# A change to a kernel

A Trainium2 kernel in raw Bass. Each change is traced through the code before it is run; then its result is given, and at the end why.

## The inputs

From the reference program:

~~~python
kernel_name = 'mk_xattn_seq_d2_seqx_r2_630cf9'
~~~

The reference program's inputs, by name, type and shape:

~~~text
x: float32 [32, 224, 512]
ctx_512: float32 [32, 750, 256]
L0_xattn_Wq: float32 [512, 512]
L0_xattn_bq: float32 [512]
L0_xattn_Wk: float32 [256, 512]
L0_xattn_bk: float32 [512]
L0_xattn_Wv: float32 [256, 512]
L0_xattn_bv: float32 [512]
L0_xattn_gamma: float32 [512]
L0_xattn_beta: float32 [512]
L1_xattn_Wq: float32 [512, 512]
L1_xattn_bq: float32 [512]
L1_xattn_Wk: float32 [256, 512]
L1_xattn_bk: float32 [512]
L1_xattn_Wv: float32 [256, 512]
L1_xattn_bv: float32 [512]
L1_xattn_gamma: float32 [512]
L1_xattn_beta: float32 [512]
~~~

## The kernel

This version passes the check below. Parts that the changes do not touch are left out, as marked.

~~~python
from contextlib import ExitStack
import concourse.bass as bass
from concourse import mybir
ALU = mybir.AluOpType
ACT = mybir.ActivationFunctionType
F32 = mybir.dt.float32
F32R = mybir.dt.float32r
LAYERS = 2
EPS = 1e-6
LOOP_TURNS = 2
LOOP_UNITS = 2 * LOOP_TURNS
R_HALF = 1
UNIT_GAP = 3
FIRST = -2
SOLO = (1, 3)
LO = 3
def make_schedule(batches):
    last = 2 * (batches - 1) + UNIT_GAP
    def exists(u):
        return 0 <= u <= last and u not in (1, last - 1)
    def count(u):
        return sum(exists(v) for v in range(max(u, -1) + 1))
    class Unit:
        def __init__(self, u, j=None):
            self.u, self.j = u, j
            self.layer = u % 2
            self.batch0 = (u - UNIT_GAP * self.layer) // 2
            self.par = u % 2
            self.par4 = u % 4
            self.slot = self.batch0 % 2
        def at(self, d):
            return Unit(self.u + d, self.j)
        @property
        def first(self):
            return self.j is None and self.batch0 == 0
        @property
        def real(self):
            return self.j is not None or exists(self.u)
        def n(self, d=0, m=1, add=0):
            if self.j is None:
                return m * count(self.u + d) + add
            return self.j * (LOOP_UNITS * m) + (m * (self.u + d) + add)
        def past(self, d):
            return self.j is not None or count(self.u + d) > 0
        def pair0(self):
            n = self.u if self.j is not None else count(self.u)
            return (n - 1) % 2
        def later(self, b):
            return self.j is not None or self.batch0 > b
        def batch(self, m=1, add=0):
            b = m * self.batch0 + add
            return b if self.j is None else self.j * (2 * m) + b
        def turns(self, m=1, add=0):
            b = m * (self.batch0 // 2 + 1) + add
            return b if self.j is None else self.j * m + b
    hi = (batches - 4) // LOOP_TURNS
    return Unit, (LO, hi, batches, last)
def build_xattn(nc, x, ctx, weights, out):
    B, T, E = x.shape
    _, M, L = ctx.shape
    P = 128
    TP, TH = T // 2, 2
    MC = 6
    MP = M // MC
    EC, LC = E // P, L // P
    HALF = MC // 2
    SCALE = float(E) ** -0.5
    assert TP <= P and MP <= P and MP * MC == M and TH * TP == T
    Unit, (LO, HI, END, LAST) = make_schedule(B)
    PIECES, RB = 4, 32
    XC, CC = T // RB, -(-M // RB)
    CFULL, CREST = M // RB, M % RB
    PC = CC // PIECES * RB
    with ExitStack() as stack:
        def sb(name, shape, dt=F32):
            return stack.enter_context(nc.sbuf_tensor(name, shape, dt))
        def bank(name):
            return stack.enter_context(nc.psum_tensor(name, [P, 512], F32))
        def sem(name):
            return stack.enter_context(nc.semaphore(name))
# ... lines 81 to 87 left out
        bv_row = sb("bv_row", [P, LAYERS, E])
        gamma_row = sb("gamma_row", [P, LAYERS, E])
        beta_row = sb("beta_row", [P, LAYERS, E])
        bq_col = sb("bq_col", [P, LAYERS, EC])
        bk_col = sb("bk_col", [P, LAYERS, EC])
        bq_sum = sb("bq_sum", [P, EC])
        ident = sb("ident", [P, P])
        ones = sb("ones", [P, 2])
        minus_half = sb("minus_half", [P, TH])
        x0 = sb("x0", [P, 2, TH, E])
        x1 = sb("x1", [P, 2, TH, E])
        y_out = sb("y_out", [P, 2, TH, E])
        raw = sb("raw", [P, 2, MC, L])
        Wq_next = sb("Wq_next", [P, EC, E])
        Wk_next = sb("Wk_next", [P, LC, E])
        Wv_next = sb("Wv_next", [P, LC, E])
        xb = sb("xb", [P, EC, XC, RB])
        cb = sb("cb", [P, LC, CC, RB])
        cT_hi = sb("cT_hi", [P, 2, LC, M], F32R)
# ... lines 107 to 117 left out
        probs = sb("probs", [P, 4, MC, T])
        psum3 = sb("psum3", [P, HALF, T])
        psum_all = sb("psum_all", [P, T])
        oT_hi = sb("oT_hi", [P, LC, T], F32R)
        oT_lo = sb("oT_lo", [P, LC, T], F32R)
        y = sb("y", [P, 2, TH, E])
        z = sb("z", [P, LAYERS, TH, E])
        bn = sb("bn", [P, 2, TH, 6])
        mv = sb("mv", [P, 2, TH, 2])
        ve = sb("ve", [P, 2, TH])
        rstd = sb("rstd", [P, 2, TH])
        nmr = sb("nmr", [P, 2, TH])
        Wq_raw = [y[:, :, :, :].rearrange("p a h e -> p (a h) e"), Wq_next[:, :, :]]
        WqT = y_out[:, :, :, :].rearrange("p a h e -> p (a h) e")
        Wk_raw = [x1[:, 0, :, :], Wk_next[:, :, :]]
        Wv_raw = [x1[:, 1, :, :], Wv_next[:, :, :]]
        WkT = probs[:, 1, :, :].rearrange("p c t -> p (c t)")[:, 0:EC * (L + 1)].rearrange("p (f l) -> p f l", f=EC)
        score_bank = [bank("score_bank0"), bank("score_bank1")]
        t_bank = [bank("t_bank0"), bank("t_bank1")]
        oq_bank = [bank("oq_bank0"), bank("oq_bank1")]
        pv_bank = [bank("pv_bank0"), bank("pv_bank1")]
        r_psum = oq_bank[R_HALF][0:TP, T:T + TH]
        consts_ready = sem("consts_ready")
        cb_cleared = sem("cb_cleared")
        q_loaded = [[sem("q_loaded00"), sem("q_loaded01")], [sem("q_loaded10"), sem("q_loaded11")]]
# ... lines 143 to 192 left out
        resid_done = sem("resid_done")
        pv_ready = sem("pv_ready")
        y_done = sem("y_done")
        bn_done = sem("bn_done")
        mv_done = sem("mv_done")
        ve_done = sem("ve_done")
# ... lines 199 to 201 left out
        zg_done = sem("zg_done")
# ... lines 203 to 205 left out
        last_probs_done = sem("last_probs_done")
        last_psum_done = sem("last_psum_done")
        last_r_ready = sem("last_r_ready")
        front_r_ready = sem("front_r_ready")
        front_psum_done = sem("front_psum_done")
        front_zg_done = sem("front_zg_done")
        front_ln_done = sem("front_ln_done")
        solo_probs_done = sem("solo_probs_done")
        last_zg_done = sem("last_zg_done")
        last_ln_done = sem("last_ln_done")
        wait_alone = sem("wait_alone")
        block = stack.enter_context(nc.Block())
        def turns(eng, turn, first=FIRST):
            for i in range(first, LOOP_TURNS * LO):
                turn(i, None)
            with eng.Fori(LO, HI) as j:
                for s in range(LOOP_TURNS):
                    turn(s, j)
            for i in range(LOOP_TURNS * HI, END):
                turn(i, None)
        def units(i, j):
            return (lambda d: Unit(2 * (i + d), j)), (lambda d: Unit(2 * (i + d) + 1, j))
        def turn_bank(u, g):
            return t_bank[0] if u.j is None and u.batch0 == 1 and g == 1 else t_bank[1]
        def turned_x(u, g):
            return turn_bank(u, g)[:, 0:2 * T].rearrange("p (e t) -> p e t", e=2)
        def turned_ctx(u, g):
            return turn_bank(u, g)[:, 0:LC * PC].rearrange("p (l m) -> p l m", l=LC)
        def piece(g):
            return slice(g * PC, min((g + 1) * PC, M))
        XB_DMAS, CB_DMAS = P // RB, P // RB * (LC + 1)
        PIECES_OF_PAIR = [-(-2 * (p + 1) * MP // PC) for p in range(HALF)]
        PAIRS_OF_PIECE = [(min((g + 1) * PC, M) - 1) // (2 * MP) + 1 for g in range(PIECES)]
        def x_in(u, h):
            return z[0:TP, 0, h, :] if u.layer else x0[0:TP, u.slot, h, :]
        last_unit, unit_in_front = Unit(LAST), Unit(LAST - 2)
        a30, a31, b29 = Unit(LAST - 5), Unit(LAST - 3), Unit(LAST - 4)
        def is_last(u):
            return u.j is None and u.u == LAST
        def is_in_front(u):
            return u.j is None and u.u == LAST - 2
        front_r = t_bank[1][0:TP, 0:TH]
        last_r = t_bank[1][0:TP, TH:2 * TH]
        def wait_last_probs(eng, c):
            if c in SOLO:
                eng.wait_ge(solo_probs_done, SOLO.index(c) + 1)
            else:
                eng.wait_ge(last_probs_done, c + 1 - sum(1 for k in SOLO if k < c))
        weight_bank = [score_bank + pv_bank + score_bank, pv_bank + [score_bank[1], score_bank[0]] + t_bank]
        fold_bank = [score_bank + pv_bank, [score_bank[1], score_bank[0]] + pv_bank]
        bq_bank, bk_bank = [t_bank[0], pv_bank[1]], [t_bank[1], pv_bank[0]]
        first_ctx_bank = oq_bank + [t_bank[0]]
        FIRST_PIECE = 2 * MP
# ... lines 259 to 261 left out
        def first_x(g):
            return t_bank[g][:, 0:2 * T].rearrange("p (e t) -> p e t", e=2)
        def first_ctx(p):
            return first_ctx_bank[p][:, 0:LC * FIRST_PIECE].rearrange("p (l m) -> p l m", l=LC)
        def first_cols(p):
            return slice(p * FIRST_PIECE, (p + 1) * FIRST_PIECE)
        @block.sync
        def _(sp):
            def load_q(l):
                W = weights[l]
                Wq = W["Wq"].rearrange("(c p) f -> p c f", p=P)
                for half in range(2):
                    cols = slice(half * E // 2, (half + 1) * E // 2)
                    sp.dma_start(Wq_raw[l][:, :, cols], Wq[:, :, cols]).then_inc(q_loaded[l][half], 16)
            def load_k(l):
                W = weights[l]
                sp.dma_start(Wk_raw[l], W["Wk"].rearrange("(c p) f -> p c f", p=P)).then_inc(k_loaded[l], 16)
            def load_v(l):
                sp.dma_start(Wv_raw[l], weights[l]["Wv"].rearrange("(c p) e -> p c e", p=P)).then_inc(v_loaded[l], 16)
            def load_rows(l):
                W = weights[l]
                sp.dma_start(bv_row[:, l, :], W["bv"].partition_broadcast(P)).then_inc(rows_loaded[l], 16)
                sp.dma_start(gamma_row[:, l, :], W["gamma"].partition_broadcast(P)).then_inc(rows_loaded[l], 16)
                sp.dma_start(beta_row[:, l, :], W["beta"].partition_broadcast(P)).then_inc(rows_loaded[l], 16)
            def load_x(u):
                if not u.real:
                    return
                if u.past(-4):
                    sp.wait_ge(resid_done, u.n(-4, 2))
                    sp.sem_inc(wait_alone, 1)
                sp.dma_start(x0[0:TP, u.slot], x[u.batch()].rearrange("(h p) e -> p h e", h=TH)).then_inc(x_loaded[u.slot], 16)
            def load_xb(u):
                if not u.real:
                    return
                if u.later(1):
                    sp.wait_ge(x_turned, u.batch(2))
                    sp.sem_inc(wait_alone, 1)
                blocks = x[u.batch()].rearrange("(c r) (k b s) -> b r k c s", r=RB, k=EC, s=RB)
                for b in range(P // RB):
                    sp.dma_start(xb[b * RB:(b + 1) * RB, :, :, :], blocks[b]).then_inc(xb_loaded, 16)
# ... lines 302 to 314 left out
            def load_ctx(u, l):
                if not u.real:
                    return
                if u.past(-4):
                    sp.wait_ge(o_ready, u.n(-1, 2, l - 1))
                    sp.sem_inc(wait_alone, 1)
                cols = slice(l * P, (l + 1) * P)
                src = ctx[u.batch()].rearrange("(c p) l -> p c l", c=MC)
                sp.dma_start(raw[0:MP, u.slot, :, cols], src[:, :, cols]).then_inc(raw_loaded[u.slot][l], 16)
            def store(u):
                if not u.real:
# ... lines 326 to 339 left out
            def load_first_ctx():
                src = ctx[0].rearrange("(c p) l -> p c l", c=MC)
                for half in range(2):
                    of = slice(half * HALF, (half + 1) * HALF)
                    sp.dma_start(raw[0:MP, 0, of, :], src[:, of, :]).then_inc(raw_loaded[0][half], 16)
# ... lines 345 to 359 left out
            def turn(i, j):
                a, b = units(i, j)
                if a(+0).later(1):
                    load_cb(a(+0))
                if a(+1).later(1):
                    load_xb(a(+1))
                if a(+1).later(1):
                    load_x(a(+1))
                if a(+0).later(1):
                    load_ctx(a(+0), 0)
                    load_ctx(a(+0), 1)
                store(b(-2))
# ... lines 372 to 417 left out
            def spread_bq(l):
                if l:
                    pe.wait_ge(bq_done, EC)
                    pe.wait_ge(A_lo_done, EC * LAYERS)
                else:
                    pe.wait_ge(b_loaded[0], 16 * 2)
                of = bq_sum if l else bq_col[:, 0, :]
                for f in range(EC):
                    ins = nc.tensor.transpose(bq_bank[l][:, f * P:(f + 1) * P], of[:, f:f + 1].to_broadcast([P, P]), ident[:, :])
                ins.then_inc(b_spread, 1)
            def spread_bk(l):
                pe.wait_ge(b_loaded[l], 16 * 2)
                if l:
                    pe.wait_ge(w_done, LAYERS)
                for f in range(EC):
                    ins = nc.tensor.transpose(bk_bank[l][:, f * P:(f + 1) * P], bk_col[:, l, f:f + 1].to_broadcast([P, P]), ident[:, :])
                ins.then_inc(b_spread, 1)
# ... lines 435 to 448 left out
            def fold_w(l):
                pe.wait_ge(A_lo_done, EC * (l + 1))
                b = fold_bank[l][2]
                for e in range(EC):
                    ins = nc.tensor.transpose(b[:, e * P:(e + 1) * P], w_col[:, e:e + 1].to_broadcast([P, P]), ident[:, :])
                ins.then_inc(w_ready, 1)
# ... lines 455 to 683 left out
            def turn(i, j):
                a, b = units(i, j)
                score_product(a(+0), 0)
                o_product(b(-1), 1)
                transpose_x(b(+0), 0)
                score_product(a(+0), 1)
                score_product(a(+0), 2)
                transpose_x(b(+0), 1)
                pv_product(b(-1), 0)
                q_product(b(+0), 0)
                pv_product(b(-1), 1)
                q_product(b(+0), 1)
                o_product(a(+0), 0)
                spread_d(b(+0))
                score_product(b(+0), 0)
                score_product(b(+0), 1)
                o_product(a(+0), 1)
                score_product(b(+0), 2)
                q_product(a(+1), 0)
                pv_product(a(+0), 0)
                spread_d(a(+1))
                pv_product(a(+0), 1)
                q_product(a(+1), 1)
                o_product(b(+0), 0)
# ... lines 708 to 723 left out
        def _(act):
            for l in range(LAYERS):
                W = weights[l]
# ... lines 727 to 730 left out
            def load_rows(first):
                W = weights[0]
                if first:
                    act.dma_start(gamma_row[:, 0, :], W["gamma"].partition_broadcast(P)).then_inc(rows_loaded[0], 16)
                    act.dma_start(beta_row[:, 0, :], W["beta"].partition_broadcast(P)).then_inc(rows_loaded[0], 16)
                else:
                    act.dma_start(bv_row[:, 0, :], W["bv"].partition_broadcast(P)).then_inc(bv_loaded, 16)
            def WkT_out(l):
                if l:
                    act.wait_ge(w_ready, l)
                act.wait_ge(b_loaded[l], 16 * 2)
                act.activation(WkT[:, :, L:L + 1], bk_col[:, l, :].unsqueeze(2), ACT.Identity).then_inc(WkT_done, 1)
                for g in range(2):
                    b = weight_bank[l][EC + g]
                    act.wait_ge(wT_ready, 6 * l + EC + g + 1)
                    act.activation(WkT[:, 2 * g:2 * g + 2, 0:L], b[:, :].rearrange("p (f l) -> p f l", f=2),
                                   ACT.Identity).then_inc(WkT_done, 1)
            def A_hi_part(l, e):
                act.wait_ge(A_ready, EC * l + e + 1)
                act.activation(A_hi[:, l, e, :], fold_bank[l][e][:, 0:L], ACT.Identity).then_inc(A_hi_done, 1)
            def Wv_hi_part(l):
                act.wait_ge(v_loaded[l], 16)
                act.activation(Wv_hi[:, l, :, :], Wv_raw[l], ACT.Identity).then_inc(Wv_hi_done, 1)
            def take_w(l):
                act.wait_ge(w_ready, l + 1)
                act.activation(w_row[:, l, :], fold_bank[l][2][:, 0:E], ACT.Identity).then_inc(w_done, 1)
            def first_ctxT_hi(p):
                act.wait_ge(ctx_turned, PIECES_OF_PAIR[p])
                act.activation(cT_hi[:, 0, :, first_cols(p)], first_ctx(p), ACT.Identity).then_inc(ctxT_hi_done, first_pieces[p])
            def ctxT_hi(u, g):
                if u.layer or not u.real:
                    return
                act.wait_ge(ctx_turned, u.batch(PIECES, g + 1))
                if u.j is not None or u.batch0 >= 2:
                    act.wait_ge(s_ready, u.n(-1, 3, PAIRS_OF_PIECE[g] - 3))
                cols = piece(g)
                act.activation(cT_hi[:, u.slot, :, cols], turned_ctx(u, g)[:, :, 0:cols.stop - cols.start],
                               ACT.Identity).then_inc(ctxT_hi_done, 1)
            def xT_hi_part(u, g):
                if not u.real:
                    return
                if u.layer:
                    act.wait_ge(xT_ready, u.batch(2, g + 1))
                    src = t_bank[0][:, 0:2 * T].rearrange("p (e t) -> p e t", e=2)
                else:
                    act.wait_ge(x_turned, u.batch(2, g + 1))
                    src = first_x(g) if u.first else turned_x(u, g)
                if u.past(-2) and g == 0:
                    act.wait_ge(q_ready, u.n(-2, 2))
                act.activation(xT_hi[:, u.par, 2 * g:2 * g + 2, :], src, ACT.Identity).then_inc(xT_hi_done, 1)
            def d_out(u):
                if not u.real:
                    return
                act.wait_ge(d_ready, u.n())
                if u.past(-1):
                    act.wait_ge(smax_done, u.n(-1, 6))
                act.activation(d_row[:, :], t_bank[0][:, 0:T], ACT.Identity).then_inc(d_done, 1)
            def q_hi(u, l):
                if not u.real:
                    return
                act.wait_ge(q_ready, u.n(m=2, add=l - 1))
                if u.past(-1) and l == 0:
                    act.wait_ge(s_ready, u.n(-1, 3))
                if u.first:
                    act.wait_ge(c_done, (LC + 1) * u.layer + l + 1)
                act.activation(qT_hi[:, l, :], oq_bank[l][:, 0:T], ACT.Identity,
                               bias=c_col[:, u.layer, l:l + 1]).then_inc(qT_hi_done, 1)
            def exps(u, half):
                if not u.real or is_last(u):
                    return
                act.wait_ge(smax_done, u.n(m=6, add=HALF * (half + 1) - 6))
                for c in range(HALF * half, HALF * (half + 1)):
                    ins = act.activation(probs[0:MP, u.par4, c, :], probs[0:MP, u.par4, c, :], ACT.Exp,
                                         bias=neg_max[0:MP, u.par4, c:c + 1], scale=-1.0, accum_out=ssum[0:MP, u.par4, c:c + 1])
                ins.then_inc(exp_done, 1)
            def last_exp(u, c):
                act.wait_ge(smax_done, u.n(m=6, add=c + 1 - 6))
                act.activation(probs[0:MP, u.par4, c, :], probs[0:MP, u.par4, c, :], ACT.Exp,
                               bias=neg_max[0:MP, u.par4, c:c + 1], scale=-1.0,
                               accum_out=ssum[0:MP, u.par4, c:c + 1]).then_inc(last_exp_done, 1)
            def last_normalise(u, c):
                act.wait_ge(last_rsum_done, c + 1)
                act.activation(probs[0:MP, u.par4, c, :], probs[0:MP, u.par4, c, :], ACT.Identity,
                               scale=rsum[0:MP, u.par4, c:c + 1]).then_inc(solo_probs_done, 1)
            def normalise(u, half):
                if not u.real or is_last(u):
                    return
                act.wait_ge(rsum_done, u.n(m=2, add=half - 1))
                for c in range(HALF * half, HALF * (half + 1)):
                    ins = act.activation(probs[0:MP, u.par4, c, :], probs[0:MP, u.par4, c, :], ACT.Identity,
                                         scale=rsum[0:MP, u.par4, c:c + 1])
                ins.then_inc(probs_done, 1)
            def o_hi(u, l, at_end=False):
                if not u.real or is_last(u) != at_end:
                    return
                act.wait_ge(o_ready, u.n(m=2, add=l - 1))
                if u.past(-1) and l == 0:
                    act.wait_ge(pv_ready, u.n(-1, 2))
                act.activation(oT_hi[:, l, :], oq_bank[l][:, 0:T], ACT.Identity).then_inc(oT_hi_done, 1)
            def standardise(u, h):
                if not u.real:
                    return
                act.wait_ge(nmr_done, u.n(m=2, add=h - 1))
                if u.past(-2):
                    act.wait_ge(zg_done, u.n(-2, 2, h - 1))
                    if u.layer == 0:
                        act.wait_ge(xT_ready, u.batch(2))
                        act.wait_ge(dot_done, u.n(1, 2))
                act.activation(z[0:TP, u.layer, h, :], y[0:TP, u.par, h, :], ACT.Identity, bias=nmr[0:TP, u.par, h:h + 1],
                               scale=rstd[0:TP, u.par, h:h + 1]).then_inc(z_done, 1)
            def turn(i, j):
                a, b = units(i, j)
                ctxT_hi(a(-1), 2)
                d_out(a(-1))
                standardise(a(-2), 0)
                standardise(a(-2), 1)
                ctxT_hi(a(-1), 3)
                o_hi(b(-2), 1)
                xT_hi_part(b(-1), 0)
                exps(a(-1), 0)
                xT_hi_part(b(-1), 1)
                xT_hi_part(a(+0), 0)
                exps(a(-1), 1)
                q_hi(b(-1), 0)
                normalise(a(-1), 0)
                normalise(a(-1), 1)
                q_hi(b(-1), 1)
                xT_hi_part(a(+0), 1)
                o_hi(a(-1), 0)
                d_out(b(-1))
                exps(b(-1), 0)
                o_hi(a(-1), 1)
                standardise(b(-2), 0)
                standardise(b(-2), 1)
                ctxT_hi(a(+0), 0)
                q_hi(a(+0), 0)
                normalise(b(-1), 0)
                exps(b(-1), 1)
                normalise(b(-1), 1)
                q_hi(a(+0), 1)
                ctxT_hi(a(+0), 1)
                o_hi(b(-1), 0)
# ... lines 873 to 957 left out
            exps(v, 1)
            normalise(v, 1)
            o_hi(v, 0)
            standardise(a31, 0)
            standardise(a31, 1)
            o_hi(v, 1)
            xT_hi_part(u, 0)
            xT_hi_part(u, 1)
            q_hi(u, 0)
            q_hi(u, 1)
            d_out(u)
            last_exp(u, 0)
            last_exp(u, 1)
            last_exp(u, 2)
            last_normalise(u, 1)
            last_exp(u, 3)
            last_exp(u, 4)
            last_normalise(u, 3)
            last_exp(u, 5)
            o_hi(u, 0, True)
            o_hi(u, 1, True)
        @block.vector
        def _(dve):
            def WqT_out(l, part):
                if l and part == 0:
                    dve.wait_ge(w_ready, l)
                    dve.wait_ge(rows_loaded[0], 16 * 2)
                    dve.wait_ge(b_loaded[1], 16 * 2)
                dve.wait_ge(wT_ready, 6 * l + part + 1)
                b = weight_bank[l][part]
                if l:
                    dve.tensor_tensor(WqT[:, part, :], b[:, :], gamma_row[:, 0, :], ALU.mult).then_inc(WqT_done, 1)
                else:
                    dve.tensor_copy(WqT[:, part, :], b[:, :]).then_inc(WqT_done, 1)
            def sum_beta(part):
                if part:
                    dve.wait_ge(bq_done, part)
                b = weight_bank[1][part]
                dve.tensor_tensor_reduce(z[:, 1, 0, :], b[:, :], beta_row[:, 0, :], 1.0, bq_col[:, 1, part:part + 1],
                                         ALU.mult, ALU.add, bq_sum[:, part:part + 1]).then_inc(bq_done, 1)
            def fold_c(l, c):
# ... lines 999 to 1005 left out
                if l:
                    dve.wait_ge(dot_done, 2 * TH)
                if c < LC:
                    of = Wk_raw[l][:, c, :]
# ... lines 1010 to 1015 left out
            def A_lo_part(l, e):
                if l and e == 0:
                    dve.wait_ge(w_ready, l)
                b = fold_bank[l][e]
                dve.wait_ge(A_hi_done, EC * l + e + 1)
                dve.tensor_tensor(A_lo[:, l, e, :], b[:, 0:L], A_hi[:, l, e, :].bitcast(F32), ALU.subtract)
                dve.tensor_copy(w_col[:, e:e + 1], b[:, L:L + 1]).then_inc(A_lo_done, 1)
            def take_w(l):
                dve.wait_ge(w_ready, l + 1)
                dve.tensor_copy(w_row[:, l, :], fold_bank[l][2][:, 0:E]).then_inc(w_done, 1)
            def Wv_lo_part(l):
                dve.wait_ge(Wv_hi_done, l + 1)
                dve.tensor_tensor(Wv_lo[:, l, :, :], Wv_raw[l], Wv_hi[:, l, :, :].bitcast(F32), ALU.subtract).then_inc(Wv_lo_done, 1)
            def first_ctxT_lo(p):
                dve.wait_ge(ctxT_hi_done, PIECES_OF_PAIR[p])
                dve.tensor_tensor(cT_lo[:, 0, :, first_cols(p)], first_ctx(p),
                                  cT_hi[:, 0, :, first_cols(p)].bitcast(F32), ALU.subtract).then_inc(ctxT_lo_done, first_pieces[p])
# ... lines 1033 to 1061 left out
            def ctxT_lo(u, g):
                if u.layer or not u.real:
                    return
                dve.wait_ge(ctxT_hi_done, u.batch(PIECES, g + 1))
                cols = piece(g)
                dve.tensor_tensor(cT_lo[:, u.slot, :, cols], turned_ctx(u, g)[:, :, 0:cols.stop - cols.start],
                                  cT_hi[:, u.slot, :, cols].bitcast(F32), ALU.subtract).then_inc(ctxT_lo_done, 1)
            def xT_lo_part(u, g):
                if not u.real:
                    return
                dve.wait_ge(xT_hi_done, u.n(m=2, add=g - 1))
                src = t_bank[0][:, 0:2 * T].rearrange("p (e t) -> p e t", e=2) if u.layer else (first_x(g) if u.first else turned_x(u, g))
                dve.tensor_tensor(xT_lo[:, u.par, 2 * g:2 * g + 2, :], src,
                                  xT_hi[:, u.par, 2 * g:2 * g + 2, :].bitcast(F32), ALU.subtract).then_inc(xT_lo_done, 1)
            def dot(u, h):
                if not u.real:
                    return
                if h == 0:
                    if u.first:
                        dve.wait_ge(w_done, u.layer + 1)
                        dve.wait_ge(c_done, (LC + 1) * (u.layer + 1))
                    if u.layer == 0:
                        dve.wait_ge(x_loaded[u.slot], u.turns(16))
                    else:
                        dve.wait_ge(z_done, u.n(-UNIT_GAP, 2))
                    if u.past(-1):
                        dve.wait_ge(d_ready, u.n(-1))
                if u.past(-1) or h:
                    dve.wait_ge(dot_done, u.n(m=2, add=h - 2))
                dve.tensor_tensor_reduce(dot_junk[0:TP, :], x_in(u, h), w_row[0:TP, u.layer, :], 1.0,
                                         c_col[0:TP, u.layer, LC:LC + 1], ALU.mult, ALU.add,
                                         d_col[0:TP, h:h + 1]).then_inc(dot_done, 1)
            def q_lo(u, l):
                if not u.real:
                    return
                if u.first:
                    dve.wait_ge(c_done, (LC + 1) * u.layer + l + 1)
                dve.wait_ge(qT_hi_done, u.n(m=2, add=l - 1))
                dve.scalar_tensor_tensor(out=qT_lo[:, l, :], in0=oq_bank[l][:, 0:T],
                                         scalar=c_col[:, u.layer, l:l + 1], in1=qT_hi[:, l, :].bitcast(F32),
                                         op0=ALU.add, op1=ALU.subtract).then_inc(qT_lo_done, 1)
            def score_max(u, c, at_end=False):
                if not u.real or is_last(u) != at_end:
                    return
                if c == 0:
                    dve.wait_ge(d_done, u.n())
                    if u.past(-4):
                        dve.wait_ge(o_ready, u.n(-4, 2))
                        dve.wait_ge(psum_done, u.n(-4))
                if c % 2 == 0:
                    dve.wait_ge(s_ready, u.n(m=3, add=c // 2 - 2))
                    dve.sem_inc(wait_alone, 1)
                b = score_bank[(u.pair0() + c // 2) % 2]
                dve.tensor_tensor_reduce(probs[0:MP, u.par4, c, :], b[0:MP, (c % 2) * T:(c % 2 + 1) * T], d_row[0:MP, :], -SCALE,
                                         3.4e38, ALU.add, ALU.min, neg_max[0:MP, u.par4, c:c + 1]).then_inc(smax_done, 1)
            def last_invert(u, c):
                dve.wait_ge(last_exp_done, c + 1)
                dve.reciprocal(rsum[0:MP, u.par4, c:c + 1], ssum[0:MP, u.par4, c:c + 1]).then_inc(last_rsum_done, 1)
            def last_normalise(u, c):
                last_invert(u, c)
                dve.wait_ge(last_rsum_done, c + 1)
                dve.tensor_scalar(probs[0:MP, u.par4, c, :], probs[0:MP, u.par4, c, :], rsum[0:MP, u.par4, c:c + 1], None,
                                  ALU.mult).then_inc(last_probs_done, 1)
            def invert_sum(u, half):
                if not u.real or is_last(u):
                    return
                cols = slice(HALF * half, HALF * (half + 1))
                dve.wait_ge(exp_done, u.n(m=2, add=half - 1))
                dve.reciprocal(rsum[0:MP, u.par4, cols], ssum[0:MP, u.par4, cols]).then_inc(rsum_done, 1)
            def o_lo(u, l, at_end=False):
                if not u.real or is_last(u) != at_end:
                    return
                dve.wait_ge(oT_hi_done, u.n(m=2, add=l - 1))
                dve.tensor_tensor(oT_lo[:, l, :], oq_bank[l][:, 0:T], oT_hi[:, l, :].bitcast(F32),
                                  ALU.subtract).then_inc(oT_lo_done, 1)
            def residual(u, h, at_end=False):
                if not u.real or is_last(u) != at_end:
                    return
                if h == 0:
                    if at_end:
                        dve.wait_ge(last_r_ready, 1)
                    elif is_in_front(u):
                        dve.wait_ge(front_r_ready, 1)
                    else:
                        dve.wait_ge(oT_hi_done, u.n(m=2, add=R_HALF - 1))
                    if u.first and u.layer:
                        dve.wait_ge(rows_loaded[1], 16 * 3)
                    elif u.first:
                        dve.wait_ge(bv_loaded, 16)
                if at_end:
                    dve.wait_ge(front_zg_done, h + 1)
                elif u.past(-2):
                    dve.wait_ge(z_done, u.n(-2, 2, h - 1))
                if u.layer and h == 0:
                    dve.wait_ge(ln_done, u.n(-UNIT_GAP, 2))
                dve.scalar_tensor_tensor(out=y[0:TP, u.par, h, :], in0=bv_row[0:TP, u.layer, :], scalar=(last_r if at_end else front_r if is_in_front(u) else r_psum)[:, h:h + 1],
                                         in1=(x0, x1)[u.layer][0:TP, u.slot, h, :],
                                         op0=ALU.mult, op1=ALU.add).then_inc(resid_done, 1)
            def add_pv(u, h, at_end=False):
                if not u.real or is_last(u) != at_end:
                    return
                dve.wait_ge(pv_ready, u.n(m=2, add=h - 1))
                dve.wait_ge(resid_done, u.n(m=2, add=h - 1))
                dve.tensor_tensor(y[0:TP, u.par, h, :], pv_bank[h][0:TP, :], y[0:TP, u.par, h, :], ALU.add).then_inc(y_done, 1)
            def half_moments(u, h, at_end=False):
                if not u.real or is_last(u) != at_end:
                    return
                dve.wait_ge(y_done, u.n(m=2, add=h - 1))
                dve.bn_stats(bn[0:TP, u.par, h, :], y[0:TP, u.par, h, :]).then_inc(bn_done, 1)
            def moments(u, h, at_end=False):
                if not u.real or is_last(u) != at_end:
                    return
                dve.wait_ge(bn_done, u.n(m=2, add=h - 1))
                dve.sem_inc(wait_alone, 1)
                dve.bn_aggr(mv[0:TP, u.par, h, :], bn[0:TP, u.par, h, :]).then_inc(mv_done, 1)
            def last_add_eps(u, h):
                dve.wait_ge(mv_done, u.n(m=2, add=h - 1))
                dve.tensor_scalar(ve[0:TP, u.par, h:h + 1], mv[0:TP, u.par, h, 1:2], EPS, None, ALU.add).then_inc(ve_done, 1)
            def add_eps(u):
                if not u.real or is_last(u):
                    return
                dve.wait_ge(mv_done, u.n(m=2))
                dve.tensor_scalar(ve[0:TP, u.par, :], mv[0:TP, u.par, :, 1], EPS, None, ALU.add).then_inc(ve_done, 1)
            def shift(u, h):
                if not u.real:
                    return
                dve.wait_ge(rstd_done, u.n())
                dve.tensor_scalar(nmr[0:TP, u.par, h:h + 1], mv[0:TP, u.par, h, 0:1], rstd[0:TP, u.par, h:h + 1], -1.0,
                                  ALU.mult, ALU.mult).then_inc(nmr_done, 1)
            def centre(u, h, done):
                if h == 0:
                    dve.wait_ge(stored[u.slot], u.turns(16, -16))
                dve.scalar_tensor_tensor(out=y_out[0:TP, u.slot, h, :], in0=y[0:TP, u.par, h, :], scalar=mv[0:TP, u.par, h, 0:1],
                                         in1=gamma_row[0:TP, u.layer, :], op0=ALU.subtract, op1=ALU.mult).then_inc(done, 1)
            def scale(u, h, centred, done):
                dve.wait_ge(rstd_done, u.n(add=h if is_last(u) else 0))
                dve.wait_ge(centred, h + 1)
                o = y_out[0:TP, u.slot, h, :]
                dve.scalar_tensor_tensor(out=o, in0=o, scalar=rstd[0:TP, u.par, h:h + 1],
                                         in1=beta_row[0:TP, u.layer, :], op0=ALU.mult, op1=ALU.add).then_inc(done, 1)
            def last_centre(u, h):
                centre(u, h, last_zg_done)
            def last_scale(u, h):
                scale(u, h, last_zg_done, last_ln_done)
            def front_centre(u, h):
                centre(u, h, front_zg_done)
            def front_scale(u, h):
                scale(u, h, front_zg_done, front_ln_done)
            def turn(i, j):
                a, b = units(i, j)
                shift(b(-2), 0)
                score_max(b(-1), 2)
                shift(b(-2), 1)
                dot(a(+0), 0)
                dot(a(+0), 1)
# ... lines 1217 to 1382 left out
            add_eps(a31)
            shift(a31, 0)
            shift(a31, 1)
            o_lo(v, 0)
            o_lo(v, 1)
            xT_lo_part(u, 0)
            residual(v, 0)
            residual(v, 1)
            xT_lo_part(u, 1)
            dot(u, 0)
            dot(u, 1)
            add_pv(v, 0)
            q_lo(u, 0)
            half_moments(v, 0)
            q_lo(u, 1)
            add_pv(v, 1)
            half_moments(v, 1)
            moments(v, 0)
            moments(v, 1)
            add_eps(v)
            score_max(u, 0, True)
            score_max(u, 1, True)
            score_max(u, 2, True)
            last_normalise(u, 0)
            score_max(u, 3, True)
            last_invert(u, 1)
            front_centre(v, 0)
            last_normalise(u, 2)
            score_max(u, 4, True)
            score_max(u, 5, True)
            last_invert(u, 3)
            front_scale(v, 0)
            last_normalise(u, 4)
            last_normalise(u, 5)
            front_centre(v, 1)
            front_scale(v, 1)
            o_lo(u, 0, True)
            o_lo(u, 1, True)
            residual(u, 0, True)
            residual(u, 1, True)
            add_pv(u, 0, True)
            half_moments(u, 0, True)
            moments(u, 0, True)
            last_add_eps(u, 0)
            add_pv(u, 1, True)
            half_moments(u, 1, True)
            moments(u, 1, True)
            last_add_eps(u, 1)
            last_centre(u, 0)
            last_scale(u, 0)
            last_centre(u, 1)
            last_scale(u, 1)
        @block.gpsimd
        def _(pool):
            pool.memset(ident[:, :], 0.0).then_inc(consts_ready, 1)
            pool.memset(ones[:, :], 1.0).then_inc(consts_ready, 1)
            pool.memset(minus_half[:, :], -0.5).then_inc(consts_ready, 1)
            pool.memset(cb[:, :, CFULL, :], 0.0).then_inc(cb_cleared, 1)
            pool.wait_ge(consts_ready, 3)
            pool.affine_select(out=ident[:, :], in_=ident[:, :], compare_op=ALU.not_equal, fill=1.0, base=0,
                               pattern=[[-1, P]], channel_multiplier=1).then_inc(consts_ready, 1)
            pool.wait_ge(consts_ready, 4)
            def first_sum_probs():
                halves = [(probs[0:MP, 0, 0, :], 1), (psum3[0:MP, 0, :], 2), (psum3[0:MP, 0, :], 3), (psum3[0:MP, 0, :], 4),
                          (psum3[0:MP, 0, :], 5)]
                for k, (of, c) in enumerate(halves):
                    if c in (1, HALF):
                        pool.wait_ge(probs_done, 1 + c // HALF)
                    if k:
                        pool.wait_ge(first_psum_done, k)
                    if c == MC - 1:
                        pool.tensor_tensor(psum_all[0:MP, :], of, probs[0:MP, 0, c, :], ALU.add).then_inc(psum_done, 1)
                    else:
                        pool.tensor_tensor(psum3[0:MP, 0, :], of, probs[0:MP, 0, c, :], ALU.add).then_inc(first_psum_done, 1)
            def sum_thirds(u):
                if not u.real or u.first and u.layer == 0:
                    return
                pool.wait_ge(probs_done, u.n(m=2))
                pool.tensor_tensor(psum3[0:MP, :, :], probs[0:MP, u.par4, 0:HALF, :], probs[0:MP, u.par4, HALF:MC, :],
                                   ALU.add).then_inc(psum3_done, 1)
            def sum_two(u):
                if not u.real or u.first and u.layer == 0:
                    return
                pool.wait_ge(psum3_done, u.n(add=-1))
                pool.tensor_tensor(psum3[0:MP, 0, :], psum3[0:MP, 0, :], psum3[0:MP, 1, :], ALU.add).then_inc(psum1_done, 1)
            def sum_probs(u):
                if not u.real or u.first and u.layer == 0:
                    return
                pool.wait_ge(psum1_done, u.n(add=-1))
                if u.past(-1):
                    pool.wait_ge(o_ready, u.n(-1, 2, R_HALF - 1))
                pool.tensor_tensor(psum_all[0:MP, :], psum3[0:MP, 0, :], psum3[0:MP, 2, :], ALU.add).then_inc(psum_done, 1)
# ... lines 1475 to 1485 left out
            def last_sum_probs(u):
                for c in range(1, MC):
# ... lines 1488 to 1495 left out
                    if c == MC - 1:
                        pool.wait_ge(o_ready, u.n(-1, 2, R_HALF - 1))
                        to, done = psum_all[0:MP, :], psum_done
                    pool.tensor_tensor(to, of, probs[0:MP, u.par4, c, :], ALU.add).then_inc(done, 1)
            def last_inverse_deviation(u, h):
                pool.wait_ge(ve_done, u.n(add=h))
                pool.tensor_tensor(rstd[0:TP, u.par, h:h + 1], ve[0:TP, u.par, h:h + 1], minus_half[0:TP, h:h + 1],
                                   ALU.pow).then_inc(rstd_done, 1)
            def inverse_deviation(u):
                if not u.real or is_last(u):
                    return
                pool.wait_ge(ve_done, u.n())
                pool.tensor_tensor(rstd[0:TP, u.par, :], ve[0:TP, u.par, :], minus_half[0:TP, :],
                                   ALU.pow).then_inc(rstd_done, 1)
            def scale(u, h):
                if not u.real:
                    return
                pool.wait_ge(z_done, u.n(m=2, add=h - 1))
                if u.first and h == 0:
                    pool.wait_ge(rows_loaded[u.layer], 16 * (2 + u.layer))
                if u.layer == 0:
                    if u.past(-1) and h == 0:
                        pool.wait_ge(resid_done, u.n(-1, 2))
                elif (u.j is not None or u.batch0 >= 2) and h == 0:
                    pool.wait_ge(stored[u.slot], u.turns(16, -16))
                pool.tensor_tensor((x1, y_out)[u.layer][0:TP, u.slot, h, :], z[0:TP, u.layer, h, :], gamma_row[0:TP, u.layer, :],
                                   ALU.mult).then_inc(zg_done, 1)
            def add_beta(u, h):
                if not u.real:
                    return
                pool.wait_ge(zg_done, u.n(m=2, add=h - 1))
                o = (x1, y_out)[u.layer][0:TP, u.slot, h, :]
                pool.tensor_tensor(o, o, beta_row[0:TP, u.layer, :], ALU.add).then_inc(ln_done, 1)
            def turn(i, j):
                a, b = units(i, j)
                scale(b(-2), 1)
                add_beta(b(-2), 0)
                add_beta(b(-2), 1)
                sum_thirds(b(-1))
                sum_two(b(-1))
                inverse_deviation(a(-1))
                sum_probs(b(-1))
                scale(a(-1), 0)
                add_beta(a(-1), 0)
                scale(a(-1), 1)
                sum_thirds(a(+0))
                sum_two(a(+0))
                add_beta(a(-1), 1)
                inverse_deviation(b(-1))
                sum_probs(a(+0))
                scale(b(-1), 0)
# ... lines 1547 to 1567 left out
_NAMES = ("Wq", "bq", "Wk", "bk", "Wv", "bv", "gamma", "beta")
def kernel(**inputs):
# ... lines 1570 to 1575 left out
    def given(name):
        a = _np.ascontiguousarray(inputs[name])
        arrays[f"in_{name}_dram"] = a
        return nc.dram_tensor(f"in_{name}_dram", a.shape, _mybir.dt.from_np(a.dtype), kind="ExternalInput").ap()
# ... lines 1580 to 1582 left out
    out = nc.dram_tensor("out_0_dram", x.shape, _mybir.dt.float32, kind="ExternalOutput").ap()
# ... lines 1584 to 1587 left out
~~~

## The check

Each version is built for the chip and then run in the instruction-level simulator with its race detector on. The run must end, and the outputs must be finite and agree with the reference within bounds. A version can fail by a data race, a semaphore race, a deadlock, NaN or inf, wrong values, a read of memory that it has not written, or a refusal by the build. The simulator fills memory that was never written with NaN and refuses most reads of bytes that still belong to an earlier tile.

## Change 1, to the kernel above

~~~diff
--- before.py
+++ after.py
@@ -12,7 +12,7 @@
 R_HALF = 1
 UNIT_GAP = 3
 FIRST = -2
-SOLO = (1, 3)
+SOLO = (0, 1, 3, 4, 5)
 LO = 3
 def make_schedule(batches):
     last = 2 * (batches - 1) + UNIT_GAP
@@ -94,6 +94,7 @@
         ident = sb("ident", [P, P])
         ones = sb("ones", [P, 2])
         minus_half = sb("minus_half", [P, TH])
+        eps_col = sb("eps_col", [P, 1])
         x0 = sb("x0", [P, 2, TH, E])
         x1 = sb("x1", [P, 2, TH, E])
         y_out = sb("y_out", [P, 2, TH, E])
@@ -124,6 +125,9 @@
         z = sb("z", [P, LAYERS, TH, E])
         bn = sb("bn", [P, 2, TH, 6])
         mv = sb("mv", [P, 2, TH, 2])
+        y_sum = sb("y_sum", [P, 2, TH])
+        y_mean = sb("y_mean", [P, 2, TH])
+        square = sb("square", [P, 2, TH])
         ve = sb("ve", [P, 2, TH])
         rstd = sb("rstd", [P, 2, TH])
         nmr = sb("nmr", [P, 2, TH])
@@ -212,6 +216,10 @@
         front_ln_done = sem("front_ln_done")
         solo_probs_done = sem("solo_probs_done")
         last_zg_done = sem("last_zg_done")
+        front_square_done = sem("front_square_done")
+        front_mean_done = sem("front_mean_done")
+        last_square_done = sem("last_square_done")
+        last_mean_done = sem("last_mean_done")
         last_ln_done = sem("last_ln_done")
         wait_alone = sem("wait_alone")
         block = stack.enter_context(nc.Block())
@@ -838,6 +846,19 @@
                         act.wait_ge(dot_done, u.n(1, 2))
                 act.activation(z[0:TP, u.layer, h, :], y[0:TP, u.par, h, :], ACT.Identity, bias=nmr[0:TP, u.par, h:h + 1],
                                scale=rstd[0:TP, u.par, h:h + 1]).then_inc(z_done, 1)
+            def sum_squares(u, h, done):
+                act.wait_ge(y_done, u.n(m=2, add=h - 1))
+                if h == 0 and is_in_front(u):
+                    act.wait_ge(zg_done, b29.n(m=2))
+                act.activation(z[0:TP, 1, h, :], y[0:TP, u.par, h, :], ACT.Square, bias=y_sum[0:TP, u.par, h:h + 1],
+                               scale=-float(E), accum_out=square[0:TP, u.par, h:h + 1]).then_inc(done, 1)
+            def mean_of(u, cols, done):
+                act.wait_ge(y_done, u.n(m=2, add=cols.stop - TH))
+                act.activation(y_mean[0:TP, u.par, cols], y_sum[0:TP, u.par, cols], ACT.Identity, scale=1.0 / E).then_inc(done, 1)
+            def variance_of(u, cols, squared):
+                act.wait_ge(squared, cols.stop)
+                act.activation(ve[0:TP, u.par, cols], square[0:TP, u.par, cols], ACT.Identity, bias=eps_col[0:TP, :],
+                               scale=float(E) ** -3).then_inc(ve_done, 1)
             def turn(i, j):
                 a, b = units(i, j)
                 ctxT_hi(a(-1), 2)
@@ -964,18 +985,29 @@
             xT_hi_part(u, 0)
             xT_hi_part(u, 1)
             q_hi(u, 0)
+            sum_squares(v, 0, front_square_done)
             q_hi(u, 1)
             d_out(u)
+            sum_squares(v, 1, front_square_done)
+            mean_of(v, slice(0, TH), front_mean_done)
+            variance_of(v, slice(0, TH), front_square_done)
             last_exp(u, 0)
             last_exp(u, 1)
+            last_normalise(u, 0)
             last_exp(u, 2)
             last_normalise(u, 1)
             last_exp(u, 3)
             last_exp(u, 4)
             last_normalise(u, 3)
             last_exp(u, 5)
+            last_normalise(u, 4)
+            last_normalise(u, 5)
             o_hi(u, 0, True)
             o_hi(u, 1, True)
+            for h in range(TH):
+                mean_of(u, slice(h, h + 1), last_mean_done)
+                sum_squares(u, h, last_square_done)
+                variance_of(u, slice(h, h + 1), last_square_done)
         @block.vector
         def _(dve):
             def WqT_out(l, part):
@@ -1157,28 +1189,30 @@
                 dve.scalar_tensor_tensor(out=y[0:TP, u.par, h, :], in0=bv_row[0:TP, u.layer, :], scalar=(last_r if at_end else front_r if is_in_front(u) else r_psum)[:, h:h + 1],
                                          in1=(x0, x1)[u.layer][0:TP, u.slot, h, :],
                                          op0=ALU.mult, op1=ALU.add).then_inc(resid_done, 1)
-            def add_pv(u, h, at_end=False):
-                if not u.real or is_last(u) != at_end:
+            def add_pv(u, h):
+                if not u.real or is_last(u) or is_in_front(u):
                     return
                 dve.wait_ge(pv_ready, u.n(m=2, add=h - 1))
                 dve.wait_ge(resid_done, u.n(m=2, add=h - 1))
                 dve.tensor_tensor(y[0:TP, u.par, h, :], pv_bank[h][0:TP, :], y[0:TP, u.par, h, :], ALU.add).then_inc(y_done, 1)
-            def half_moments(u, h, at_end=False):
-                if not u.real or is_last(u) != at_end:
+            def add_and_sum(u, h):
+                dve.wait_ge(pv_ready, u.n(m=2, add=h - 1))
+                dve.wait_ge(resid_done, u.n(m=2, add=h - 1))
+                dve.tensor_tensor_reduce(y[0:TP, u.par, h, :], pv_bank[h][0:TP, :], y[0:TP, u.par, h, :], 1.0, 0.0,
+                                         ALU.add, ALU.add, y_sum[0:TP, u.par, h:h + 1]).then_inc(y_done, 1)
+            def half_moments(u, h):
+                if not u.real or is_last(u) or is_in_front(u):
                     return
                 dve.wait_ge(y_done, u.n(m=2, add=h - 1))
                 dve.bn_stats(bn[0:TP, u.par, h, :], y[0:TP, u.par, h, :]).then_inc(bn_done, 1)
-            def moments(u, h, at_end=False):
-                if not u.real or is_last(u) != at_end:
+            def moments(u, h):
+                if not u.real or is_last(u) or is_in_front(u):
                     return
                 dve.wait_ge(bn_done, u.n(m=2, add=h - 1))
                 dve.sem_inc(wait_alone, 1)
                 dve.bn_aggr(mv[0:TP, u.par, h, :], bn[0:TP, u.par, h, :]).then_inc(mv_done, 1)
-            def last_add_eps(u, h):
-                dve.wait_ge(mv_done, u.n(m=2, add=h - 1))
-                dve.tensor_scalar(ve[0:TP, u.par, h:h + 1], mv[0:TP, u.par, h, 1:2], EPS, None, ALU.add).then_inc(ve_done, 1)
             def add_eps(u):
-                if not u.real or is_last(u):
+                if not u.real or is_last(u) or is_in_front(u):
                     return
                 dve.wait_ge(mv_done, u.n(m=2))
                 dve.tensor_scalar(ve[0:TP, u.par, :], mv[0:TP, u.par, :, 1], EPS, None, ALU.add).then_inc(ve_done, 1)
@@ -1188,10 +1222,11 @@
                 dve.wait_ge(rstd_done, u.n())
                 dve.tensor_scalar(nmr[0:TP, u.par, h:h + 1], mv[0:TP, u.par, h, 0:1], rstd[0:TP, u.par, h:h + 1], -1.0,
                                   ALU.mult, ALU.mult).then_inc(nmr_done, 1)
-            def centre(u, h, done):
+            def centre(u, h, mean, done):
+                dve.wait_ge(*mean)
                 if h == 0:
                     dve.wait_ge(stored[u.slot], u.turns(16, -16))
-                dve.scalar_tensor_tensor(out=y_out[0:TP, u.slot, h, :], in0=y[0:TP, u.par, h, :], scalar=mv[0:TP, u.par, h, 0:1],
+                dve.scalar_tensor_tensor(out=y_out[0:TP, u.slot, h, :], in0=y[0:TP, u.par, h, :], scalar=y_mean[0:TP, u.par, h:h + 1],
                                          in1=gamma_row[0:TP, u.layer, :], op0=ALU.subtract, op1=ALU.mult).then_inc(done, 1)
             def scale(u, h, centred, done):
                 dve.wait_ge(rstd_done, u.n(add=h if is_last(u) else 0))
@@ -1200,11 +1235,11 @@
                 dve.scalar_tensor_tensor(out=o, in0=o, scalar=rstd[0:TP, u.par, h:h + 1],
                                          in1=beta_row[0:TP, u.layer, :], op0=ALU.mult, op1=ALU.add).then_inc(done, 1)
             def last_centre(u, h):
-                centre(u, h, last_zg_done)
+                centre(u, h, (last_mean_done, h + 1), last_zg_done)
             def last_scale(u, h):
                 scale(u, h, last_zg_done, last_ln_done)
             def front_centre(u, h):
-                centre(u, h, front_zg_done)
+                centre(u, h, (front_mean_done, 1), front_zg_done)
             def front_scale(u, h):
                 scale(u, h, front_zg_done, front_ln_done)
             def turn(i, j):
@@ -1389,59 +1424,49 @@
             residual(v, 0)
             residual(v, 1)
             xT_lo_part(u, 1)
+            add_and_sum(v, 0)
             dot(u, 0)
             dot(u, 1)
-            add_pv(v, 0)
             q_lo(u, 0)
-            half_moments(v, 0)
+            add_and_sum(v, 1)
             q_lo(u, 1)
-            add_pv(v, 1)
-            half_moments(v, 1)
-            moments(v, 0)
-            moments(v, 1)
-            add_eps(v)
             score_max(u, 0, True)
             score_max(u, 1, True)
+            last_invert(u, 0)
             score_max(u, 2, True)
-            last_normalise(u, 0)
             score_max(u, 3, True)
             last_invert(u, 1)
+            score_max(u, 4, True)
+            last_normalise(u, 2)
+            last_invert(u, 3)
+            score_max(u, 5, True)
+            last_invert(u, 4)
             front_centre(v, 0)
-            last_normalise(u, 2)
-            score_max(u, 4, True)
-            score_max(u, 5, True)
-            last_invert(u, 3)
+            last_invert(u, 5)
             front_scale(v, 0)
-            last_normalise(u, 4)
-            last_normalise(u, 5)
             front_centre(v, 1)
             front_scale(v, 1)
             o_lo(u, 0, True)
             o_lo(u, 1, True)
             residual(u, 0, True)
+            add_and_sum(u, 0)
             residual(u, 1, True)
-            add_pv(u, 0, True)
-            half_moments(u, 0, True)
-            moments(u, 0, True)
-            last_add_eps(u, 0)
-            add_pv(u, 1, True)
-            half_moments(u, 1, True)
-            moments(u, 1, True)
-            last_add_eps(u, 1)
+            add_and_sum(u, 1)
             last_centre(u, 0)
+            last_centre(u, 1)
             last_scale(u, 0)
-            last_centre(u, 1)
             last_scale(u, 1)
         @block.gpsimd
         def _(pool):
             pool.memset(ident[:, :], 0.0).then_inc(consts_ready, 1)
             pool.memset(ones[:, :], 1.0).then_inc(consts_ready, 1)
             pool.memset(minus_half[:, :], -0.5).then_inc(consts_ready, 1)
+            pool.memset(eps_col[:, :], EPS).then_inc(consts_ready, 1)
             pool.memset(cb[:, :, CFULL, :], 0.0).then_inc(cb_cleared, 1)
-            pool.wait_ge(consts_ready, 3)
+            pool.wait_ge(consts_ready, 4)
             pool.affine_select(out=ident[:, :], in_=ident[:, :], compare_op=ALU.not_equal, fill=1.0, base=0,
                                pattern=[[-1, P]], channel_multiplier=1).then_inc(consts_ready, 1)
-            pool.wait_ge(consts_ready, 4)
+            pool.wait_ge(consts_ready, 5)
             def first_sum_probs():
                 halves = [(probs[0:MP, 0, 0, :], 1), (psum3[0:MP, 0, :], 2), (psum3[0:MP, 0, :], 3), (psum3[0:MP, 0, :], 4),
                           (psum3[0:MP, 0, :], 5)]
~~~

### Trace

1. The diff, hunk by hunk:
 - `SOLO` grows from (1, 3) to (0, 1, 3, 4, 5). It feeds `wait_last_probs`.
 - New SBUF: `eps_col` [P,1], and `y_sum`, `y_mean`, `square` [P,2,TH].
 - Four new semaphores: front/last `square_done` and `mean_done`.
 - ACT gains `sum_squares` (writes z[:,1,h] and `square`), `mean_of` (`y_mean`) and `variance_of` (`ve`, `ve_done`).
 - The ACT tail places these and adds `last_normalise` for 0, 4, 5.
 - DVE: `add_pv`, `half_moments`, `moments`, `add_eps` now skip the last two units. `add_and_sum` is new and `last_add_eps` is gone.
 - `centre` takes a mean wait and reads `y_mean`.
 - The DVE tail is reordered.
 - Pool: a fourth memset increments `consts_ready`; the two Pool waits go from 3 and 4 to 4 and 5.
 - The new tensors hold 4 + 3·16 = 52 bytes per partition, which is small.

2. SOLO counts. DVE inverts in the order 0, 1, 2, 3, 4, 5, so `last_rsum_done` reaches c+1 exactly when c is inverted. ACT normalises 0, 1, 3, 4, 5 in that order, which matches `SOLO.index(c) + 1` = 1..5. Chunk 2 alone increments `last_probs_done`; the wait is 2 + 1 − 2 = 1. The counts agree. The body of `last_sum_probs` is partly left out.

3. Can the ACT and DVE tails lock? DVE does max 0, max 1, then `last_invert(u, 0)` needing exp 0, which needs only max 0. ACT exp 1 needs max 1, already issued. ACT normalise 0 needs invert 0. ACT exp 2 needs max 2, which follows invert 0. ACT normalise 1 needs invert 1, which needs exp 1. Exp 3 needs max 3, which stands before invert 1. Exp 4 needs max 4, after invert 1. DVE normalise 2 needs exp 2. Invert 3 needs exp 3; max 5 follows, and ACT exp 5 needs it. ACT normalise 3 before exp 5 needs invert 3, which needs no exp 5. Invert 4 needs exp 4 and invert 5 needs exp 5. No cycle appears.

4. Front statistics. ACT `sum_squares(v, 0)` waits `y_done` 2n−1, given by `add_and_sum(v, 0)`, which stands before `q_lo(u, 0)` on DVE. `sum_squares(v, 1)` waits 2n, given after `q_lo(u, 0)`, whose `qT_hi_done` comes from the earlier `q_hi(u, 0)`. That closes without a cycle. z[:,1] was last read by Pool `scale(b29)`: LAST is odd, so LAST−4 is layer 1, and `act.wait_ge(zg_done, b29.n(m=2))` covers both halves.

5. Arithmetic. With S the sum, (−E·y + S)² = E²(y−mean)². Its sum is E³·var, and scale `float(E) ** -3` plus `eps_col` gives var + EPS. The mean is S/E. Values agree.

6. `ve_done` counts. Front: one increment in `variance_of`, meeting `u.n()`. Last: h = 0 gives count(LAST), h = 1 gives one more, meeting `u.n(add=h)`. `mv_done` is waited only by units before the front now, so its missing increments starve no printed wait.

7. Does `residual(u, h)` overwrite y[par] while ACT still squares unit v? DVE `front_scale(v, 0)` waits `rstd_done`, Pool's increment waits `ve_done`, and `variance_of` waits `front_square_done` 2. Both squares are complete before the residual. The same chain covers reuse of `y_sum`, `square` and `ve`. `y_mean` for the last unit is written after `y_done` of that unit, which follows the DVE centres of v, whose completion `front_zg_done` guards.

8. Operands. `add_and_sum` reads one PSUM tensor and one SBUF tensor, all starting at partition 0. The Trainium skill's PSUM page allows one PSUM tensor input to VectorE, so this form is legal. ACT biases, where given, use [P,1] columns, also legal.

9. Pool constants. Before: ident memset, ones, minus_half give 3, `wait 3`, then `affine_select` raises the count to 4. Thus 4 meant "ident finished". After: ident, ones, minus_half, eps_col give 4, Pool waits 4, then `affine_select` raises it to 5. Now 4 means only "the memsets are done".

10. Who else waits on `consts_ready`? TensorE reads `ident` in every transpose, for example in `spread_bq` and `fold_w`. The first such waits are in left-out opening lines. What can they be? `affine_select` increments only `consts_ready`, and the printed total from Pool is 4. `cb_cleared` is incremented before it. Pool's later increments, such as `first_psum_done`, depend on `probs_done`, and so on scores and transposes already made. Hence, in the passing version, the ordering of ident before TensorE has to come from a wait for 4 outside Pool: 3 would not cover the select and 5 would never arrive.

11. Did the diff raise that wait? The hunks jump from old 212/new 216 to old 838/new 846. The semaphore hunk adds four lines, bringing the offset to 8, and the next hunk starts at offset 8. No line of the TensorE block changed. The later ACT and DVE hunks contain no `consts_ready`. So the outside wait still asks for 4.

12. Consequence: that wait is met by the `eps_col` memset. The `affine_select` then writes ident, reading it in place, with nothing ordering it before the first transposes' reads. Weight DMAs may make the read late in time, but they give no edge from Pool's select. The wait itself has one ordered source of its fourth increment, so it is not a semaphore race. `eps_col` itself is covered by count 4 and, later, by Pool's increments before ACT uses it.

13. Weighing. Tail counts, lifetimes and arithmetic hold as printed. The fault is the shifted meaning of `consts_ready` 4, present at the very start and on every schedule as a missing order. The forecast is a data race on `ident` between Pool's `affine_select` and TensorE's transposes. The exact wait line is left out, but its value is forced by step 10.

Verdict before the run: it fails with a data race (chance of passing: 8 in 100).

### Result

The version failed with a data race.

~~~text
RaceCondition: Single-core race (core 0)
READ(ident) without proper synchronization with prior op WRITE(ident) which is Pool instruction #11, but this READ is only synchronized with Pool instructions through #8.
Prior Instruction I-7094 :  PL TensorScalarAffineSelect out=[dt.float32@ident_set:[[128, 128], [1, 128]]] in=[R[Pool_val_1065353216_7095], dt.float32@ident_set:[[128, 128], [1, 128]]] base=0 pattern=[[-1, 128]] channel_multiplier=1 compare_op=AluOpType.not_equal fill_value=nan  update:S[consts_ready]++1
Current Instruction I-595 :  PE Matmult wait:S[q_loaded00]>=16 out=[dt.float32@score_bank0_set:[[512, 128], [1, 128]]] in=[dt.float32@ident_set:[[128, 128], [1, 128]], dt.float32@y_set:[[2048, 128], [1, 128]]] start_tensor_calc=True stop_tensor_calc=True is_transpose=True tile_size=(128, 128) tile_position=(0, 0) 
~~~

## Trying a fix

Steps 9 to 12 found it: the message's Pool instruction #11 is `affine_select` writing `ident`, and PE is synchronized only through #8, which matches the `eps_col` memset that now supplies count 4. The fix lets the select supply that count again and gives `eps_col` a later fifth count, awaited by ACT in `variance_of`.

~~~diff
--- before.py
+++ after.py
@@ -857,4 +857,5 @@
                 act.activation(y_mean[0:TP, u.par, cols], y_sum[0:TP, u.par, cols], ACT.Identity, scale=1.0 / E).then_inc(done, 1)
             def variance_of(u, cols, squared):
+                act.wait_ge(consts_ready, 5)
                 act.wait_ge(squared, cols.stop)
                 act.activation(ve[0:TP, u.par, cols], square[0:TP, u.par, cols], ACT.Identity, bias=eps_col[0:TP, :],
@@ -1462,10 +1463,10 @@
             pool.memset(ones[:, :], 1.0).then_inc(consts_ready, 1)
             pool.memset(minus_half[:, :], -0.5).then_inc(consts_ready, 1)
-            pool.memset(eps_col[:, :], EPS).then_inc(consts_ready, 1)
             pool.memset(cb[:, :, CFULL, :], 0.0).then_inc(cb_cleared, 1)
-            pool.wait_ge(consts_ready, 4)
+            pool.wait_ge(consts_ready, 3)
             pool.affine_select(out=ident[:, :], in_=ident[:, :], compare_op=ALU.not_equal, fill=1.0, base=0,
                                pattern=[[-1, P]], channel_multiplier=1).then_inc(consts_ready, 1)
-            pool.wait_ge(consts_ready, 5)
+            pool.wait_ge(consts_ready, 4)
+            pool.memset(eps_col[:, :], EPS).then_inc(consts_ready, 1)
             def first_sum_probs():
                 halves = [(probs[0:MP, 0, 0, :], 1), (psum3[0:MP, 0, :], 2), (psum3[0:MP, 0, :], 3), (psum3[0:MP, 0, :], 4),
~~~

Three memsets make 3, the select makes 4, so a wait for 4 covers `ident` again. The `eps_col` increment comes after Pool's own wait for 4, so it cannot stand in for an increment that such a wait counts. ACT's wait for 5 depends on opening Pool work alone and adds no cycle. The remaining risk is a tail fault hidden so far, chiefly how the left-out lines of `last_sum_probs` and TensorE use the larger `SOLO`. Chance of passing: 84 in 100.

The patched version passed the check.

The simulator run confirms that the race on `ident` is gone and that the tail, kept as changed, shows no further fault; the patched version was not run on a chip. It cures the fault and keeps all the change set out to do. ACT gains one wait for 5 in `variance_of`, on opening Pool work. No run tested that hunk alone, so its need is not proven. TensorE's wait for 4 stays an inference about left-out lines.

## Why change 1 failed

The rule is that a wait for a count orders its engine only behind the increments that make up that count and the work that is ordered before them. It rests on the Trainium skill's architecture overview: engines run independently and only semaphores order them.

Before the change, `pool.wait_ge(consts_ready, 3)` stood between the three memsets and the select, so the fourth increment could come only from the select. A chip could transpose with a zero or half-written identity in the failing version, although the weight load may often hide it (not run).

The trace in hindsight. The cause was reached properly. Steps 9 to 12 decided it, and they hold. Rechecked: 52 bytes per partition held by the new tensors, `last_probs_done` 1 for chunk 2, solo counts 1 to 5, and the offset of 8 lines at old 838/new 846. Step 10 inferred TensorE's left-out wait for 4; the message supports it without printing it, and so does the pass once the select supplied the fourth count again. Step 2 left `last_sum_probs` open; the patched version, which keeps the tail as changed, settles that and the tail's order for the simulator only.

To carry over. When an increment is added to a semaphore that other engines wait on by a fixed count, recount which instruction now supplies that count for every waiter, including waiters in blocks the diff does not touch.
